# Start-up of the first row block: order of the Vector engine's layer-norm steps, the engine that makes the second half of the high rows, and the counts of rows_hi and rows_lo

A Trainium2 kernel in raw Bass, reviewed for correctness before it was run.

## The reference

~~~python
import numpy as np
import jax
import jax.numpy as jnp
def _softmax(x, axis=-1):
    return jax.nn.softmax(x, axis=axis)
def _gelu(x):
    return jax.nn.gelu(x, approximate=True)
def _silu(x):
    return jax.nn.silu(x)
def _sigmoid(x):
    return jax.nn.sigmoid(x)
def _layernorm(x, axis=-1, eps=1e-05):
    m = jnp.mean(x, axis=axis, keepdims=True)
    v = jnp.var(x, axis=axis, keepdims=True)
    return (x - m) / jnp.sqrt(v + eps)
def _scatter_add(tgt, idx, src, axis=0):
    return tgt.at[idx].add(src)
def _segment_sum(src, seg, n):
    return jax.ops.segment_sum(src, seg, n)
kernel_name = 'mk_recurrent_d1_jaxref_r4_507147'
def setup_inputs(seed: int=0):
    np.random.seed(seed)
    _w = jnp.asarray
    def _L0_attn_setup():
        import jax, jax.numpy as jnp
        import numpy as np
        import math
        NUM_RFS = 256
        DIM = 256
        OUT_DIM = 256
        B, S = (4, 512)
        def _rfs(xw, ab, AB, gs):
            dot_products = jnp.einsum('...d,rd->...r', xw, ab[:, None] * gs)
            correction = (0.5 * jnp.sum(xw * xw, axis=-1))[..., None] * (ab * ab)
            return 1.0 / math.sqrt(NUM_RFS) * AB * jnp.exp(dot_products - correction)
        key = jax.random.key(seed)
        k1, k2, k3, k4 = jax.random.split(key, 4)
        x = jax.random.normal(k1, (B, S, DIM), dtype=jnp.float32) * 0.03
        input_weights = jax.random.normal(k2, (OUT_DIM, DIM), dtype=jnp.float32) * 0.03
        xis = jax.random.uniform(k3, (NUM_RFS,), dtype=jnp.float32) * 0.5
        proj_matrix = jax.random.normal(k4, (NUM_RFS, DIM), dtype=jnp.float32)
        return {'x': x, 'input_weights': input_weights, 'xis': xis, 'proj_matrix': proj_matrix}
    _L0_attn_in = _L0_attn_setup()
    def _L0_ffn_setup():
        import jax, jax.numpy as jnp
        import numpy as np
        D_IN, D_HID = (256, 1024)
        def _ternary(key, shape):
            return jax.random.randint(key, shape, -1, 2).astype(jnp.float32)
        def _tlin(x, w, s):
            return jnp.einsum('bsi,oi->bso', x, w) * s
        key = jax.random.key(seed)
        ks = jax.random.split(key, 12)
        inv = lambda fan: 1.0 / np.sqrt(fan).astype(np.float32)
        return {'x': jax.random.normal(ks[0], (4, 512, D_IN), dtype=jnp.float32), 'w1_w': _ternary(ks[1], (D_HID, D_IN)), 'w1_s': jax.random.uniform(ks[2], (D_HID,), dtype=jnp.float32) * inv(D_IN), 'w2_w': _ternary(ks[3], (D_HID, D_IN)), 'w2_s': jax.random.uniform(ks[4], (D_HID,), dtype=jnp.float32) * inv(D_IN), 'h1_w': _ternary(ks[5], (D_HID, D_HID)), 'h1_s': jax.random.uniform(ks[6], (D_HID,), dtype=jnp.float32) * inv(D_HID), 'h2_w': _ternary(ks[7], (D_HID, D_HID)), 'h2_s': jax.random.uniform(ks[8], (D_HID,), dtype=jnp.float32) * inv(D_HID), 'w3_w': _ternary(ks[9], (D_IN, D_HID)), 'w3_s': jax.random.uniform(ks[10], (D_IN,), dtype=jnp.float32) * inv(D_HID)}
    _L0_ffn_in = _L0_ffn_setup()
    _d = {'L0_attn_x': _L0_attn_in['x'], 'L0_attn_input_weights': _L0_attn_in['input_weights'], 'L0_attn_xis': _L0_attn_in['xis'], 'L0_attn_proj_matrix': _L0_attn_in['proj_matrix'], 'L0_ffn_w1_w': _L0_ffn_in['w1_w'], 'L0_ffn_w1_s': _L0_ffn_in['w1_s'], 'L0_ffn_w2_w': _L0_ffn_in['w2_w'], 'L0_ffn_w2_s': _L0_ffn_in['w2_s'], 'L0_ffn_h1_w': _L0_ffn_in['h1_w'], 'L0_ffn_h1_s': _L0_ffn_in['h1_s'], 'L0_ffn_h2_w': _L0_ffn_in['h2_w'], 'L0_ffn_h2_s': _L0_ffn_in['h2_s'], 'L0_ffn_w3_w': _L0_ffn_in['w3_w'], 'L0_ffn_w3_s': _L0_ffn_in['w3_s']}
    _x0 = _d['L0_attn_x']
    _d['L0_attn_x'] = jax.random.normal(jax.random.fold_in(jax.random.key(seed), 1), (8, 1024, 256), dtype=_x0.dtype)
    del _x0
    return _d
def reference(L0_attn_x, L0_attn_input_weights, L0_attn_xis, L0_attn_proj_matrix, L0_ffn_w1_w, L0_ffn_w1_s, L0_ffn_w2_w, L0_ffn_w2_s, L0_ffn_h1_w, L0_ffn_h1_s, L0_ffn_h2_w, L0_ffn_h2_s, L0_ffn_w3_w, L0_ffn_w3_s):
    def _L0_attn_ref(x, input_weights, xis, proj_matrix):
        import jax, jax.numpy as jnp
        import numpy as np
        import math
        NUM_RFS = 256
        DIM = 256
        OUT_DIM = 256
        B, S = (4, 512)
        def _rfs(xw, ab, AB, gs):
            dot_products = jnp.einsum('...d,rd->...r', xw, ab[:, None] * gs)
            correction = (0.5 * jnp.sum(xw * xw, axis=-1))[..., None] * (ab * ab)
            return 1.0 / math.sqrt(NUM_RFS) * AB * jnp.exp(dot_products - correction)
        ab = xis
        AB = jnp.exp(xis)
        weights = _rfs(input_weights, ab, AB, proj_matrix)
        feats = _rfs(x, ab, AB, proj_matrix)
        return jnp.einsum('bsr,or->bso', feats, weights)
    def _L0_ffn_ref(x, w1_w, w1_s, w2_w, w2_s, h1_w, h1_s, h2_w, h2_s, w3_w, w3_s):
        import jax, jax.numpy as jnp
        import numpy as np
        D_IN, D_HID = (256, 1024)
        def _ternary(key, shape):
            return jax.random.randint(key, shape, -1, 2).astype(jnp.float32)
        def _tlin(x, w, s):
            return jnp.einsum('bsi,oi->bso', x, w) * s
        h = jax.nn.silu(_tlin(x, w1_w, w1_s)) * _tlin(x, w2_w, w2_s)
        h = jax.nn.gelu(_tlin(h, h1_w, h1_s), approximate=False)
        h = jax.nn.gelu(_tlin(h, h2_w, h2_s), approximate=False)
        return _tlin(h, w3_w, w3_s)
    x = L0_attn_x
    xn = _layernorm(x, axis=-1)
    s = _L0_attn_ref(xn, L0_attn_input_weights, L0_attn_xis, L0_attn_proj_matrix)
    g = _silu(_L0_ffn_ref(xn, L0_ffn_w1_w, L0_ffn_w1_s, L0_ffn_w2_w, L0_ffn_w2_s, L0_ffn_h1_w, L0_ffn_h1_s, L0_ffn_h2_w, L0_ffn_h2_s, L0_ffn_w3_w, L0_ffn_w3_s))
    x = x + s * g
    return x
_drawn_inputs = setup_inputs
def setup_inputs(seed=0):
    import zlib
    import numpy as np
    out = dict(_drawn_inputs(seed))
    spreads = {}
    factors = {}
    for name, (base, spread) in spreads.items():
        noise = np.random.default_rng([zlib.crc32(name.encode()), seed]).standard_normal(out[name].shape)
        drawn = base * np.exp(spread * noise) if base else spread * noise
        out[name] = jnp.asarray(drawn.astype(out[name].dtype))
    for name, factor in factors.items():
        out[name] = (out[name] * factor).astype(out[name].dtype)
    return out
~~~

## The kernel before

This version passed the check below.

Parts that the change does not touch are left out, as marked.

~~~python
from contextlib import ExitStack
import concourse.bass as bass
from concourse import mybir
P = 128
D = 256
H = 1024
R = 256
T = 512
NB = T // P
KD = D // P
KH = H // P
Q = KH // 2
RSQRT_SEED = float(0x5F3759DF)
ALU = mybir.AluOpType
ACT = mybir.ActivationFunctionType
F32 = mybir.dt.float32
F32R = mybir.dt.float32r
F16 = mybir.dt.float16
BF16 = mybir.dt.bfloat16
I32 = mybir.dt.int32
PIECES = ["A11", "A21", "A12", "A22", "S2", "S3", "S4", "S1"]
FAST = [("A11", "b11"), ("A12", "b21"), ("S2", "t2"), ("S1", "t1"), ("S3", "t3"), ("S4", "b22"), ("A22", "t4")]
SUMS = [("t1", "b12", "b11"), ("t2", "b22", "t1"), ("t3", "b22", "b12"), ("t4", "b21", "t2")]
NW = len(FAST)
RING = 11
RAW = 8
WEIGHTS = 2 * D * H + 2 * H * H + H * D
LOOK = 512
LOOKS = WEIGHTS // P // LOOK
LOOKS_A_TILE = 7
WARM = 14
POWER_X = 2.0 ** 18
POWER = [2.0 ** 17, 2.0 ** 12, 2.0 ** 9]
GATE_MAX, SQUARE_MAX, LEAST = 1.0 / 16.0, 1.0 / 32.0, 2.0 ** -9
W12 = [(0, 2), (2, 4), (4, 8)]
FOLD = [0, 1, 2, 4, 3, 4, 3, 4]
GATE = ["b11", "b21", "t2", "t1", "t3", "t4", "b22"]
SEVEN = 7
EIGHT = KH - SEVEN
FIRST_BANK, OTHER_BANK = (7, 5, 2, 3, 7, 0, 1), (4, 6, 0, 1, 5, 2, 3)
ROUNDS = [[(p, n) for p, n in ((0, i), (1, i), (2, i - 1), (3, i - 1)) if 0 <= n < len(GATE)] for i in range(len(GATE) + 1)]
ROUNDS[5] = ROUNDS[5][2:] + ROUNDS[5][:2]
ROWS_AT = {(1, 3): (0,), (2, 3): (1,), (3, 2): (2,), (3, 3): (3, 4), (4, 3): (5, 6), (5, 2): (7, 8), (5, 3): (9,), (6, 2): (10, 11),
# ... lines 44 to 46 left out
MORE = [[(p, n) for p in range(Q, SEVEN)] for n in range(len(GATE))]
TURN = {pn: i for i, pn in enumerate(sum(ROUNDS + MORE, []))}
TURNS = [("step", 0), ("round", 0), ("round", 1), ("round", 2), ("step", 1), ("round", 3), ("round", 4), ("mix", 0), ("round", 5),
         ("round", 6), ("mix", 1)]
GATED = {(m, j): i for i, (m, j) in enumerate([(0, 0), (0, 1), (1, 0), (1, 1), (7, 0), (2, 0), (2, 1), (3, 0), (3, 1), (7, 1),
                                               (4, 0), (5, 0), (6, 0), (4, 1), (5, 1), (6, 1)])}
PAIRS0 = [((6, 7), (4, 5), (2, 3))[n % 3] for n in range(2 * KH)]
PAIRS = [(4, 6), (4, 6)]
# ... lines 55 to 74 left out
def build(nc, x, win, proj, cols_in, w3s_in, wT, out):
    NH = x.shape[0] // T
    NT = NH // 2
    END = NT - 1
    with ExitStack() as ctx:
        def sb(name, shape, dt=F32):
            return ctx.enter_context(nc.sbuf_tensor(name, shape, dt))
        def sem(name):
            return ctx.enter_context(nc.semaphore(name))
# ... lines 84 to 101 left out
        PS = sb("PS", [P, 4, P])
        with ExitStack() as first:
            def sf(name, shape, dt=F32):
                return first.enter_context(nc.sbuf_tensor(name, shape, dt))
            with ExitStack() as before_f:
                early = before_f.enter_context(nc.sbuf_tensor("early", [P, 2 * Q, T], F32))
# ... lines 108 to 113 left out
            PT = sf("PT", [P, KD, R])
            WS = sf("WS", [P, KD, D])
# ... lines 116 to 134 left out
        ps = ctx.enter_context(nc.psum_tensor("ps", [P, 8, T], F32))
        hs = [nc.dram_tensor(f"hs{layer}", [Q, P, len(PIECES), T], F32).ap() for layer in range(2)]
        q_h = nc.dram_tensor("q_h", [NH, P, NB], F32).ap()
        z_h = nc.dram_tensor("z_h", [2, 4, 32, NB * KD, 4, 32], F32).ap()
        s_h = nc.dram_tensor("s_h", [NH, P, NB, D], F32).ap()
# ... lines 140 to 154 left out
        WF = side[:, 1024:1536].rearrange("p (a b) -> p a b", a=KD)
# ... lines 156 to 221 left out
        G_STATS = 2 * NB + 3 + 9 + NB
        SCALED, COPIED, SQUARES = 0, 2, 4
        NORMS, SQUARED_XIS, ROW, SUM, AMPS = 0, 2, 3, 4, 6
# ... lines 225 to 233 left out
            return (2 * t + L) * Q + m + 1
        def n_sum(t, L, i, g):
            return (2 * t + L) * 8 + 2 * i + g + 1
        def n_gate(h, m):
            t, j = h // 2, h % 2
            if t == 0:
                return KH * j + m + 1
            return 2 * KH * t + GATED[m, j] + 1
        def n_gate_both(h, m):
            return max(n_gate(h, m), n_gate(h, m + 1))
        def n_step(t, n):
            return n + 1 if t == 0 else 2 * KH + 2 * EIGHT * (t - 1) + n + 1
        def n_seven(t, p):
            return SEVEN * (t - 1) + p + 1
        def n_third(t, p):
            return (SEVEN + 1 - p % 2) // 2 * (t - 1) + p // 2 + 1
        def n_turn(t, p, n):
            return len(TURN) * (t - 1) + TURN[p, n] + 1
        def n_down(t, n, b):
            return (4 * t + n) * NB + b + 1
        def n_rows_hi(h):
            return 2 * h + 1 if h < 2 else h + 2
        def n_rows_lo(h):
            return 2 * h + 3 if h < 2 else h + 4
        def n_feat(h):
            return 2 * h + 2 if h < 2 else h + 3
        def n_norm(h):
            return h + 1 if h < 2 else 2 + h // 2
        def n_y(h):
            return h ^ 1 if h < NH - 2 else NH - 2
        def n_x(h):
            return 16 * ((h + 1) // 2)
        pieces = [(t, L, w, k) for t in range(NT) for L in range(2) for w in range(NW) for k in range(Q)]
        def comes_raw(n):
            t, L, w, _ = pieces[n]
            return t == 0 and FAST[w][0][0] == "A" and (L, w) != (1, NW - 1)
        ring_count = [0] * RING
        fed = []
        for n in range(len(pieces)):
            if comes_raw(n):
                fed.append((d_first[n], 16) if n < RAW else (d_first[n // 2 % 12], 48))
            else:
                ring_count[n % RING] += 16
                fed.append((d_ring[n % RING], ring_count[n % RING]))
        def used(n):
# ... lines 279 to 287 left out
        ORDER = [("b11", 0, 0), ("b22", 1, 1), ("b12", 1, 0), ("b21", 0, 1)]
        ORDER_END = [("b22", 1, 1), ("b12", 1, 0), ("b11", 0, 0), ("b21", 0, 1)]
        LAST = {"b11": 0, "b22": 1, "b12": 2, "b21": 3}
# ... lines 291 to 331 left out
        def _(e):
            on = Once(e)
            def load_x(h):
# ... lines 335 to 337 left out
                elif h >= 4:
                    on.wait_ge(seven_mm, 7 * (h // 2 - 1))
                e.dma_start(xin[j][:, :, :], x_h[h]).then_inc(d_x[j], 16)
            def norms_out(h):
                j = h % 2
# ... lines 343 to 380 left out
            for part in range(2):
                e.dma_start(xin[0][:, 2 * part:2 * part + 2, :], x_h[0][:, 2 * part:2 * part + 2, :]).then_inc(d_x0[part], 16)
            e.dma_start(cols[:, :], cols_in).then_inc(d_cols, 16)
            on.wait_ge(d_x0[1], 16)
            load_x(1)
            e.dma_start(pj, proj.rearrange("(a p) d -> p a d", p=P)).then_inc(d_pj, 16)
            e.dma_start(wi, win.rearrange("(a p) d -> p a d", p=P)).then_inc(d_wi, 16)
            for t in range(NT):
# ... lines 389 to 395 left out
                else:
# ... lines 397 to 399 left out
                    else:
                        on.wait_ge(seven_mm, 7 * t)
                        e.dma_start(xin[0][:, :, :], x_h[h0]).then_inc(d_x[0], 16)
                    store_y(h0 - 1)
                    load_res(h0 - 2)
# ... lines 405 to 444 left out
            for b in range(NB):
                if b < 2:
                    on.wait_ge(pool_end, b + 1)
                else:
                    on.wait_ge(end_out, b)
                e.dma_start(o_h[NH - 2][:, b, :], xin[0][:, b, :]).then_inc(d_out, 16)
            on.wait_ge(flag_set, 1)
            value = e.value_load(flag)
# ... lines 453 to 456 left out
        def _(e):
# ... lines 458 to 604 left out
            for b in range(2):
                on.wait_ge(end_y, b + 1)
                on.wait_ge(d_x[0], 16 * NT)
                e.tensor_tensor(xin[0][:, b, :], xin[0][:, b, :], y_of(NH - 2)[:, b, :], ALU.add).then_inc(pool_end, 1)
            on.wait_ge(flag_set, 1)
            value = e.value_load(flag)
# ... lines 611 to 653 left out
        def _(e):
            on = Once(e)
            def turn_rows(h, banks):
                j = h % 2
                for b in range(NB):
                    on.wait_ge(xn, NB * h + b + 1)
                    for kd in range(KD):
                        tr = e.transpose(ps[:, banks[kd], b * P:(b + 1) * P], xin[j][:, b, kd * P:(kd + 1) * P], ident[:, :])
                        if b == NB - 1:
                            tr.then_inc(rows_turned, 1)
            def turn_first_rows():
                for b in range(NB):
# ... lines 666 to 668 left out
                    if b % 2:
                        tr.then_inc(rows_turned, 1)
            def turn_own(dst, src, blk):
                for b in range(KD):
# ... lines 673 to 684 left out
                    on.wait_ge((silu, gated)[i], (n_step(t, was), n_gate(*step_of(t, was)))[i])
                elif t:
                    on.wait_ge((g_c12, g_silu0)[n], n_seven(t, i))
            def gate_step(t, n, g):
                h, m = step_of(t, n)
                pair = (PAIRS if t else PAIRS0)[n]
                on.wait_ge(rows_hi, n_rows_hi(h))
                if t == 0:
                    for i in range(2):
                        on.wait_ge(d_w12[i][w12_part(m)], 16)
                gate_banks_free(t, n, 0)
                if g:
                    on.wait_ge(rows_lo, n_rows_lo(h))
                gate_product(pair[0], w1, h, m, g, True, False)
                gate_banks_free(t, n, 1)
                gate_product(pair[1], w2, h, m, g, True, False)
                on.wait_ge(rows_lo, n_rows_lo(h))
                gate_product(pair[0], w1, h, m, 1 - g, False, True).then_inc(gate_mm, 1)
                gate_product(pair[1], w2, h, m, 1 - g, False, True).then_inc(gate_mm, 1)
            def first_steps():
                for part in range(2):
                    on.wait_ge(*((rows_hi, 1), (rows_lo, 1))[part])
                    here = slice(part * T // 2, (part + 1) * T // 2)
                    for m in range(2):
                        for i, w in enumerate((w1, w2)):
                            on.wait_ge(d_w12[i][w12_part(m)], 16)
                            for k in range(KD):
                                e.matmul(ps[:, PAIRS0[m][i], here], w[:, k, m * P:(m + 1) * P], xT_hi[0][:, k, here], start=k == 0, stop=False,
                                         skip_group_check=True)
                on.wait_ge(rows_lo, n_rows_lo(0))
                for m in range(2):
                    for i, w in enumerate((w1, w2)):
                        for k in range(KD):
                            mm = e.matmul(ps[:, PAIRS0[m][i], :], short(w[:, k, m * P:(m + 1) * P]), xT_lo[0][:, k, :], start=False,
                                          stop=k == KD - 1, skip_group_check=True)
                        mm.then_inc(gate_mm, 1)
            def first_free(t, bank):
                if bank == 7:
                    on.wait_ge(c_sum["b12"], n_block(t - 1, 1, Q - 1))
                elif bank >= 4:
                    on.wait_ge(seven_sum, 7 * (t - 1) + {5: 1, 4: 5, 6: 6}[bank])
                else:
                    on.wait_ge(scaled_y, 2 * n_y(2 * t - 1 - (bank < 2)) + 1 + bank % 2)
            def gate_seven(t, turn, lows):
                on.wait_ge(wsum_made, 4)
                for h in (2 * t, 2 * t + 1):
                    on.wait_ge(rows_hi, n_rows_hi(h))
                    on.wait_ge(rows_lo, n_rows_lo(h))
                T_hi, T_lo = slots_hi[(t - 1) % 2], slots_lo[(t - 1) % 2]
                for p, n, g, begun in [(p, n, (lows, 1 - lows)[g], g) for g in range(2) for p, n in turn]:
# ... lines 735 to 832 left out
            def seven(t, i):
                A, B, E = (ps[:, bank, :] for bank in (4, 5, 6))
# ... lines 835 to 952 left out
        def general_scalar(e, on):
            for h in range(NH):
                for kd in range(KD):
                    on.wait_ge(g_turned, KD * h + kd + 1)
                    e.activation(gxT[:, kd, :], ps[:, kd, :], ACT.Identity).then_inc(g_xT, 1)
                for m in range(KH):
                    on.wait_ge(g_gate, KH * h + m + 1)
                    if m:
                        on.wait_ge(g_gated, KH * h + m)
                    e.activation(gstage[:, :], ps[:, 2 + 2 * (m % 2), :], ACT.Silu, scale=whole_col(0, m)).then_inc(g_silu, 1)
                for L in range(2):
                    for m in range(KH):
                        on.wait_ge(g_layer, KH * (2 * h + L) + m + 1)
                        e.activation(gact[1 - L][:, m, :], ps[:, 2 + m % 4, :], ACT.Gelu, scale=whole_col(2 + L, m)).then_inc(g_gelu, 1)
                on.wait_ge(g_scaled, NB * (h + 1))
                e.activation(gy[:, :, :], gy[:, :, :], ACT.Silu).then_inc(g_silu_y, 1)
        @block.scalar
        def _(e):
            on = Once(e)
            def rows_high(h):
                on.wait_ge(turned_f, 2 * h + 2)
                e.activation(xT_hi[h % 2][:, :, :], xTf[h % 2][:, :, :], ACT.Identity, scale=POWER_X).then_inc(rows_hi, 1)
            def gate_silu(t, n):
                h, m = step_of(t, n)
                on.wait_ge(gate_mm, 2 * n_step(t, n) - 1)
                if n >= 2:
                    on.wait_ge(gated, n_gate(*step_of(t, n - 2)))
                e.activation(stage[n % 2][:, :], ps[:, (PAIRS if t else PAIRS0)[n][0], :], ACT.Silu, scale=scale_col(0, m)).then_inc(silu, 1)
            def gate_seven(t, turn):
                for p, n in turn:
                    A = ps[:, FIRST_BANK[p], :]
# ... lines 984 to 986 left out
                    if n == 0:
                        on.wait_ge(t_lo, 2 * t)
                        e.activation(c11, A, ACT.Identity).then_inc(g1_kept, 1)
                    elif n == 2:
                        if p >= Q:
                            on.wait_ge(gated, n_gate(2 * t, p - Q))
                        e.activation(c12, A, ACT.Identity).then_inc(g2_kept, 1)
                    elif n == 4 and p % 2 == 0:
                        if p == SEVEN - 1:
                            on.wait_ge(pool_out, NB * (n_y(2 * t - 1) + 1))
                        elif p >= Q:
                            on.wait_ge(gated, n_gate(2 * t + 1, p - Q))
                        e.activation(c22, A, ACT.Identity).then_inc(g3_kept, 1)
            def gate_silus(t, part, ps_):
                for p in ps_:
                    _, _, c21, c22 = seven_places(t, p)
                    if part == 0:
# ... lines 1004 to 1006 left out
                        elif p >= Q:
                            on.wait_ge(gated, n_gate(2 * t + 1, p - 2))
                        e.activation(c21, ps[:, FIRST_BANK[p], :], ACT.Silu, scale=scale_col(0, p)).then_inc(g_silu0, 1)
                    else:
                        on.wait_ge(g_c22, n_seven(t, p))
                        e.activation(c22, c22, ACT.Silu, scale=scale_col(0, p)).then_inc(g_silu1, 1)
            def rows_sums_high(t):
                here = slots_hi[t % 2]
                on.wait_ge(row_sum, 4 * t + 4)
                on.wait_ge(down_mm, n_down(t, place_of(t, "b22"), NB - 1))
                e.activation(here[:, 0:2, :], rows[:, 2:4, :], ACT.Identity, scale=POWER_X).then_inc(t_hi, 1)
                e.activation(here[:, 2:4, :], late_sums(t), ACT.Identity, scale=POWER_X).then_inc(t_hi, 1)
            def high(t, L, w, g):
                name = FAST[w][1]
# ... lines 1021 to 1033 left out
                i = (t + L + w) % 2
                e.activation(both(slots_hi[i], g), both(quad[at[t][L][name]], g), ACT.Identity, scale=POWER[L]).then_inc(hi, 1)
            def high_last(t, name, g):
                i = last_slot(t, name)
# ... lines 1038 to 1045 left out
                else:
                    on.wait_ge(prod, n_prod(t, 1, {"b22": 5, "b12": 6}[name], Q - 1))
                e.activation(both(slots_hi[i], g), both(quad[at[t][2][name]], g), ACT.Identity, scale=POWER[2]).then_inc(last_hi, 1)
            def mixed_out(t, h, banks):
                j = h % 2
                for i in range(2):
# ... lines 1052 to 1054 left out
                    else:
                        on.wait_ge(pool_y, NB * (n_y(h - 2) + 1))
                        on.wait_ge(d_s[j], 16 * (h // 2))
                    e.activation(pair_rows(s[j], i), ps[:, banks[i], :], ACT.Identity).then_inc(mixed, 1)
            def features(t, j):
                on.wait_ge(seven_sum, 7 * (t - 1) + (5, 7)[j])
# ... lines 1061 to 1065 left out
            def block_out(t, L, name, m, kept):
# ... lines 1067 to 1069 left out
                on.wait_ge(c_sum[name], n_block(t, L, m))
                e.activation(q[:, m, :], q[:, m, :], ACT.Gelu, scale=col).then_inc(gelu[name], 1)
            def product_out(t, L, w, m):
                v, b11, b21, t1 = (at[t][L][n] for n in ("v", "b11", "b21", "t1"))
# ... lines 1074 to 1076 left out
                if w == 0:
                    e.activation(quad[v][:, m, :], here, ACT.Identity).then_inc(p1_kept, 1)
                elif w == 2:
                    e.activation(quad[b11][:, m, :], here, ACT.Identity).then_inc(u2_kept, 1)
                elif w == 4:
                    e.activation(quad[t1][:, m, :], here, ACT.Identity).then_inc(u3_kept, 1)
                elif w == 6:
                    e.activation(quad[b21][:, m, :], here, ACT.Gelu, scale=scale_col(2 + L, Q + m)).then_inc(gelu["b21"], 1)
                before_w, before_m = (w, m - 1) if m else (w - 1, Q - 1)
                if before_w == 1:
# ... lines 1087 to 1091 left out
            def look(i):
# ... lines 1093 to 1095 left out
                on.wait_ge(look_step, i)
                if part == 0:
                    e.activation(v, v, ACT.Abs).then_inc(look_step, 1)
                elif part == 1:
                    e.activation(signs[:, :], v, ACT.Sign, accum_out=tally[:, 2 * n:2 * n + 1]).then_inc(look_step, 1)
                elif part == 2:
                    e.activation(v, v, ACT.Sign, bias=1.0, scale=-1.0).then_inc(look_step, 1)
                else:
                    e.activation(signs[:, :], v, ACT.Abs, accum_out=tally[:, 2 * n + 1:2 * n + 2]).then_inc(look_step, 1)
            def seven_out(t, i):
                A = ps[:, 4, :]
                place = at[t + 1][0]["v"]
                on.wait_ge(seven_mm, 7 * t + i + 1)
                if i == 0:
                    on.wait_ge(last_lo, n_last(t, LAST["b22"], 1))
                    e.activation(quad[place][:, 0, :], A, ACT.Identity).then_inc(seven_kept, 1)
                elif i == 2:
                    e.activation(quad[place][:, KD, :], A, ACT.Identity).then_inc(seven_kept, 1)
                elif i == 4:
                    e.activation(quad[place][:, KD + 1, :], A, ACT.Identity).then_inc(seven_kept, 1)
            for part in range(2):
                on.wait_ge(stat, (2, 4)[part])
                on.wait_ge(const, 3)
                e.activation(sm[:, 0, 2 * part:2 * part + 2], mv[:, 2 * part:2 * part + 2, 1], ACT.Sqrt, bias=eps[:, :]).then_inc(root, 1)
            on.wait_ge(d_cols, 16)
            for begin, end, power in ((0, 16, POWER_X), (16, 24, POWER[0]), (24, 32, POWER[1])):
                e.activation(cols_s[:, begin:end], cols[:, begin:end], ACT.Copy, scale=1.0 / power).then_inc(cols_scaled, 1)
            on.wait_ge(rows_turned, 1)
            e.activation(xT_hi[0][:, :, 0:T // 2], ps[:, 0:2, 0:T // 2], ACT.Identity, scale=POWER_X).then_inc(rows_hi, 1)
            on.wait_ge(cols_scaled, 3)
            for t in range(NT):
                h0, h1 = 2 * t, 2 * t + 1
                for m in range(KH if t == 0 else 0):
                    if t == 0 and m == 1:
                        on.wait_ge(d_pj, 16)
                        for a in range(KD):
                            e.activation(pj[:, a, :], pj[:, a, :], ACT.Copy, scale=xis[:, a:a + 1]).then_inc(own_act, 1)
                    if t == 0 and m == 3:
                        on.wait_ge(own_turned, 2)
                        e.activation(PT[:, :, :], ps[:, 0, :].rearrange("p (a b) -> p a b", a=2), ACT.Identity).then_inc(own_act, 1)
                        on.wait_ge(own_turned, 4)
                        e.activation(wt, ps[:, 1, :].rearrange("p (a b) -> p a b", a=2), ACT.Identity).then_inc(own_act, 1)
                        on.wait_ge(d_wi, 16)
                        for a in range(KD):
                            e.activation(WF[:, 0, :], wi[:, a, :], ACT.Square, accum_out=ssw[:, a:a + 1]).then_inc(own_act, 1)
                            on.wait_ge(own_act, SQUARES + a + 1)
                    if t == 0 and m == 6:
                        for kd in range(KD):
                            on.wait_ge(rows_turned, 3 + kd)
                            e.activation(xT_hi[1][:, kd, :], ps[:, kd, :], ACT.Identity, scale=POWER_X).then_inc(rows_hi, 1)
                    gate_silu(t, m)
                if t:
# ... lines 1148 to 1170 left out
                if t == 0:
                    e.activation(amp[:, 0, :], xis, ACT.Exp).then_inc(own_amp, 1)
                    for r in range(KD):
# ... lines 1174 to 1176 left out
                        on.wait_ge(own_vec, AMPS + 2)
                        e.activation(WS[:, r, :], WF[:, r, :], ACT.Copy, scale=amp[:, 2, r:r + 1]).then_inc(own_made, 1)
                    on.wait_ge(d_fold[1], 16)
                    for n in range(2 * KD):
# ... lines 1181 to 1278 left out
        def _(e):
            on = Once(e)
            stats = [0]
            def step(made):
                made.then_inc(stat, 1)
                stats[0] += 1
                return stats[0]
            def first_means(part):
                on.wait_ge(d_x0[part], 16)
                e.bn_stats(st[:, 2 * part, :], xin[0][:, 2 * part, :])
                return step(e.bn_stats(st[:, 2 * part + 1, :], xin[0][:, 2 * part + 1, :]))
            def first_aggregate(part, after):
                on.wait_ge(stat, after)
                e.bn_aggr(mv[:, 2 * part, :], st[:, 2 * part, :])
                return step(e.bn_aggr(mv[:, 2 * part + 1, :], st[:, 2 * part + 1, :]))
# ... lines 1294 to 1296 left out
            def first_square(part, after):
                y, u = (sm[:, i, 2 * part:2 * part + 2] for i in (1, 2))
                on.wait_ge(stat, after)
                return step(e.scalar_tensor_tensor(out=u, in0=y, scalar=-0.5, in1=y, op0=ALU.mult, op1=ALU.mult))
            def first_times(part, after):
                u = sm[:, 2, 2 * part:2 * part + 2]
                on.wait_ge(stat, after)
                return step(e.scalar_tensor_tensor(out=u, in0=mv[:, 2 * part:2 * part + 2, 1], scalar=1e-5, in1=u, op0=ALU.add, op1=ALU.mult))
            def first_better(part, after):
                y, u = (sm[:, i, 2 * part:2 * part + 2] for i in (1, 2))
                on.wait_ge(stat, after)
                return step(e.scalar_tensor_tensor(out=y, in0=u, scalar=1.5, in1=y, op0=ALU.add, op1=ALU.mult))
            def normalise(h, b, after):
                j = h % 2
                i = NB * j + b
                on.wait_ge(stat, after)
                e.tensor_scalar(xin[j][:, b, :], xin[j][:, b, :], mv[:, i, 0:1], sm[:, 1, i:i + 1], ALU.subtract, ALU.mult).then_inc(xn, 1)
            def means(h, b):
                j = h % 2
# ... lines 1316 to 1319 left out
            def aggregate(n0, n1):
                on.wait_ge(stat, stats[0])
                for i in range(n0, n1):
                    step(e.bn_aggr(mv[:, i, :], st[:, i, :]))
            def seed(n0, n1):
                var, y = (sm[:, i, n0:n1] for i in (0, 1))
                on.wait_ge(stat, stats[0])
                step(e.tensor_scalar(var, mv[:, n0:n1, 1], 1e-5, None, ALU.add))
                on.wait_ge(stat, stats[0])
                step(e.tensor_scalar(y.bitcast(I32), var.bitcast(I32), 1, None, ALU.logical_shift_right))
                on.wait_ge(stat, stats[0])
# ... lines 1331 to 1339 left out
            def norms(h, n0, n1):
                y, q = (sm[:, i, n0:n1] for i in (1, 3))
                on.wait_ge(stat, stats[0])
                if h >= 2:
                    for j in range(2):
                        on.wait_ge(d_qout[j], 16 * (h // 2))
                step(e.tensor_tensor(q, mv[:, n0:n1, 1], y, ALU.mult))
                on.wait_ge(stat, stats[0])
                e.scalar_tensor_tensor(out=q, in0=q, scalar=-0.5 * D, in1=y, op0=ALU.mult, op1=ALU.mult).then_inc(norm, 1)
            def next_rows(h0, i):
# ... lines 1350 to 1382 left out
            def split_rows(h):
                j = h % 2
                on.wait_ge(rows_hi, n_rows_hi(h))
                e.scalar_tensor_tensor(out=xT_lo[j][:, :, :], in0=xTf[j][:, :, :], scalar=POWER_X, in1=xT_hi[j][:, :, :].bitcast(F32),
                                       op0=ALU.mult, op1=ALU.subtract).then_inc(rows_lo, 1)
            def gate(t, n):
                h, m = step_of(t, n)
# ... lines 1390 to 1484 left out
            def sizes_of_scales():
                e.tensor_tensor(sizes[:, 4:36], cols[:, 0:32], cols[:, 0:32], ALU.mult).then_inc(odd_count, 1)
                on.wait_ge(odd_count, 1)
                for begin, most in ((0, GATE_MAX), (16, SQUARE_MAX)):
                    e.tensor_scalar(tally[:, 2 * LOOKS + begin:2 * LOOKS + begin + 16], sizes[:, 4 + begin:20 + begin], most ** 2,
                                    None, ALU.is_gt).then_inc(odd_count, 1)
                e.reduce_sum(sizes[:, 0:4], sizes[:, 4:36].rearrange("p (l m) -> p l m", l=4), mybir.AxisListType.X).then_inc(odd_count, 1)
                on.wait_ge(odd_count, 4)
                e.tensor_scalar(tally[:, 2 * LOOKS + 32:2 * LOOKS + 36], sizes[:, 0:4], LEAST ** 2, None, ALU.is_lt).then_inc(odd_count, 1)
            def sums_of_rows(t):
                h0, h1 = 2 * t + 2, 2 * t + 3
# ... lines 1496 to 1507 left out
            def seven(t, i):
                B, A, E = (ps[:, bank, :] for bank in (5, 4, 6))
# ... lines 1510 to 1521 left out
                    exponent(0, 0, q[0, 0])
                elif i == 4:
                    on.wait_ge(seven_kept, 3 * t + 3)
                    e.tensor_tensor(q[1, 1], E, q[1, 1], ALU.add).then_inc(seven_sum, 1)
                    on.wait_ge(seven_sum, 7 * t + 3)
                    exponent(1, 1, q[1, 1])
                elif i == 5:
                    exponent(1, 0, A)
                elif i == 6:
                    e.tensor_tensor(q[0, 1], E, q[0, 1], ALU.add).then_inc(seven_sum, 1)
                    on.wait_ge(seven_sum, 7 * t + 6)
                    exponent(0, 1, q[0, 1])
            def scale_y(h):
                t, j = h // 2, h % 2
                n = 3 if j == 0 else 2 if t < END else 1
                on.wait_ge(own_vec, AMPS + 3)
                for i in range(2):
                    on.wait_ge(down_mm, n_down(t, n, 2 * i + 1))
                    e.tensor_tensor(y_rows(h, i).rearrange("p (a b) -> p a b", a=2), ps[:, 2 * j + i, :].rearrange("p (a b) -> p a b", a=2),
                                    w3c[:, :, :].to_broadcast([P, 2, D]), ALU.mult).then_inc(scaled_y, 1)
            a0 = first_aggregate(0, first_means(0))
            a1 = first_means(1)
            a1 = first_aggregate(1, a1)
            a0 = first_inverse(0)
            a0 = first_square(0, a0)
            a1 = first_inverse(1)
            a0 = first_times(0, a0)
            a1 = first_square(1, a1)
            a0 = first_better(0, a0)
            a1 = first_times(1, a1)
            normalise(0, 0, a0)
            a1 = first_better(1, a1)
            normalise(0, 1, a0)
            normalise(0, 2, a1)
            normalise(0, 3, a1)
            norms(0, 0, NB)
            on.wait_ge(rows_turned, 2)
            e.tensor_scalar(xT_hi[0][:, :, T // 2:T], ps[:, 2:4, 0:T // 2], POWER_X, None, ALU.mult).then_inc(rows_lo, 1)
            for part in range(2):
                here = slice(part * T // 2, (part + 1) * T // 2)
                on.wait_ge(*((rows_hi, 1), (rows_lo, 1))[part])
                e.scalar_tensor_tensor(out=xT_lo[0][:, :, here], in0=ps[:, 2 * part:2 * part + 2, 0:T // 2], scalar=POWER_X,
                                       in1=xT_hi[0][:, :, here].bitcast(F32), op0=ALU.mult, op1=ALU.subtract).then_inc(rows_lo, 1)
            for kd in range(KD):
                e.tensor_copy(xTf[0][:, kd, :].rearrange("p (a b) -> p a b", a=2), ps[:, kd:kd + 3:2, 0:T // 2]).then_inc(turned_f, 1)
            for t in range(NT):
                h0, h1 = 2 * t, 2 * t + 1
                for m in range(KH if t == 0 else 0):
                    if t == 0:
                        for i in range(3 * m - 1, 3 * m + 2):
                            if 0 <= i < 10:
                                second_rows(i)
                        if m == 2:
                            on.wait_ge(own_act, SQUARES + KD)
                            for b in range(KD):
                                e.tensor_scalar(QBw[:, b, :], ssw[:, b:b + 1].to_broadcast([P, P]), -0.5, None, ALU.mult).then_inc(own_vec, 1)
                            on.wait_ge(d_cols, 16)
                            e.tensor_tensor(ab2[:, :], xis, xis, ALU.mult).then_inc(own_vec, 1)
                        elif m == 4:
                            on.wait_ge(own_turned, 5)
                            e.tensor_copy(qw, ps[:, 1, 0:D]).then_inc(own_vec, 1)
                            on.wait_ge(own_vec, ROW + 1)
                            on.wait_ge(own_vec, SQUARED_XIS + 1)
                            on.wait_ge(own_dots, KD)
                            for r in range(KD):
                                e.scalar_tensor_tensor(out=WF[:, r, :], in0=qw, scalar=ab2[:, r:r + 1], in1=ps[:, 0, r * D:(r + 1) * D],
                                                       op0=ALU.mult, op1=ALU.add).then_inc(own_vec, 1)
                        elif m == 6:
                            for kd in range(KD):
                                on.wait_ge(rows_hi, 2 + kd)
                                e.scalar_tensor_tensor(out=xT_lo[1][:, kd, :], in0=ps[:, kd, :], scalar=POWER_X, in1=xT_hi[1][:, kd, :].bitcast(F32),
                                                       op0=ALU.mult, op1=ALU.subtract).then_inc(rows_lo, 1)
                        elif m == 7:
                            for kd in range(KD):
                                e.tensor_copy(xTf[1][:, kd, :], ps[:, kd, :]).then_inc(turned_f, 1)
                    gate(t, m)
                if t:
                    scale_y(h0 - 2)
                    for turn in ROUNDS:
                        gate_seven(t, turn)
                    gate_block(t, 0)
                    gate_block(t, 1)
                    gate(t, 0)
                    gate_seven(t, MORE[1])
                    gate_block(t, 2)
                    gate_block(t, 3)
                    gate(t, 1)
                    gate_seven(t, MORE[4])
                    low(t, 0, 0, 0)
                    low(t, 0, 0, 1)
                    gate_seven(t, MORE[6])
# ... lines 1613 to 1622 left out
                if t == 0:
                    on.wait_ge(own_amp, 1)
                    e.tensor_scalar(amp[:, 1, :], amp[:, 0, :], 1.0 / 16.0, None, ALU.mult).then_inc(own_vec, 1)
                    on.wait_ge(own_vec, AMPS + 1)
                    e.tensor_tensor(amp[:, 2, :], amp[:, 1, :], amp[:, 1, :], ALU.mult).then_inc(own_vec, 1)
                    on.wait_ge(d_w3s, 16)
                    e.tensor_scalar(w3c[:, 0, :], w3c[:, 0, :], 1.0 / POWER[2], None, ALU.mult).then_inc(own_vec, 1)
                    for n in range(2 * KD):
                        j, r = n // KD, n % KD
# ... lines 1632 to 1708 left out
                for n in range(4):
# ... lines 1710 to 1723 left out
                    if t == END and n == 1:
                        on.wait_ge(silu_y, n_y(h1) + 1)
                        on.wait_ge(mixed, 2 * h1 + 2)
                        gated_all = step(e.tensor_tensor(y_of(h1), y_of(h1), s[1][:, :, :], ALU.mult))
                        on.wait_ge(stat, gated_all)
                        on.wait_ge(d_res, 16 * (n_y(h1) + 1))
                        e.tensor_tensor(res[:, :, :], res[:, :, :], y_of(h1), ALU.add).then_inc(end_out, 1)
# ... lines 1731 to 1738 left out
            def end_added(b):
                on.wait_ge(end_y, b + 1)
                on.wait_ge(d_x[0], 16 * NT)
                e.tensor_tensor(xin[0][:, b, :], xin[0][:, b, :], y_of(NH - 2)[:, b, :], ALU.add).then_inc(end_out, 1)
            end_scaled(0)
            end_scaled(1)
# ... lines 1745 to 1756 left out
def kernel(**inputs):
# ... lines 1758 to 1776 left out
    t = {k: nc.dram_tensor(k, v.shape, mybir.dt.from_np(v.dtype), kind="ExternalInput").ap()
         for k, v in arrays.items()}
    out = nc.dram_tensor("out_0", arrays["in_x"].shape, F32, kind="ExternalOutput").ap()
# ... lines 1780 to 1784 left out
~~~

## The change

The change shortens the path from the first load of x to the first gate matmuls. The Vector engine works on the first half's inverse root while the second half's statistics are still being gathered, so the first two blocks are normalised earlier. The high part of the second half is now made by the Scalar engine, like that of the first half. The Vector engine then only subtracts to get the low parts. The numbering of `rows_hi` and `rows_lo` follows the new producers.

~~~diff
--- before.py
+++ after.py
@@ -251,11 +251,11 @@
             return len(TURN) * (t - 1) + TURN[p, n] + 1
         def n_down(t, n, b):
             return (4 * t + n) * NB + b + 1
         def n_rows_hi(h):
-            return 2 * h + 1 if h < 2 else h + 2
+            return 2 * h + 2 if h < 2 else h + 3
         def n_rows_lo(h):
-            return 2 * h + 3 if h < 2 else h + 4
+            return 2 * h + 2 if h < 2 else h + 3
         def n_feat(h):
             return 2 * h + 2 if h < 2 else h + 3
         def n_norm(h):
             return h + 1 if h < 2 else 2 + h // 2
@@ -702,9 +702,9 @@
                 gate_product(pair[0], w1, h, m, 1 - g, False, True).then_inc(gate_mm, 1)
                 gate_product(pair[1], w2, h, m, 1 - g, False, True).then_inc(gate_mm, 1)
             def first_steps():
                 for part in range(2):
-                    on.wait_ge(*((rows_hi, 1), (rows_lo, 1))[part])
+                    on.wait_ge(rows_hi, part + 1)
                     here = slice(part * T // 2, (part + 1) * T // 2)
                     for m in range(2):
                         for i, w in enumerate((w1, w2)):
                             on.wait_ge(d_w12[i][w12_part(m)], 16)
@@ -1113,16 +1113,18 @@
                     e.activation(quad[place][:, KD, :], A, ACT.Identity).then_inc(seven_kept, 1)
                 elif i == 4:
                     e.activation(quad[place][:, KD + 1, :], A, ACT.Identity).then_inc(seven_kept, 1)
             for part in range(2):
-                on.wait_ge(stat, (2, 4)[part])
+                on.wait_ge(stat, (2, 7)[part])
                 on.wait_ge(const, 3)
                 e.activation(sm[:, 0, 2 * part:2 * part + 2], mv[:, 2 * part:2 * part + 2, 1], ACT.Sqrt, bias=eps[:, :]).then_inc(root, 1)
             on.wait_ge(d_cols, 16)
             for begin, end, power in ((0, 16, POWER_X), (16, 24, POWER[0]), (24, 32, POWER[1])):
                 e.activation(cols_s[:, begin:end], cols[:, begin:end], ACT.Copy, scale=1.0 / power).then_inc(cols_scaled, 1)
             on.wait_ge(rows_turned, 1)
             e.activation(xT_hi[0][:, :, 0:T // 2], ps[:, 0:2, 0:T // 2], ACT.Identity, scale=POWER_X).then_inc(rows_hi, 1)
+            on.wait_ge(rows_turned, 2)
+            e.activation(xT_hi[0][:, :, T // 2:T], ps[:, 2:4, 0:T // 2], ACT.Identity, scale=POWER_X).then_inc(rows_hi, 1)
             on.wait_ge(cols_scaled, 3)
             for t in range(NT):
                 h0, h1 = 2 * t, 2 * t + 1
                 for m in range(KH if t == 0 else 0):
@@ -1539,28 +1541,29 @@
                     on.wait_ge(down_mm, n_down(t, n, 2 * i + 1))
                     e.tensor_tensor(y_rows(h, i).rearrange("p (a b) -> p a b", a=2), ps[:, 2 * j + i, :].rearrange("p (a b) -> p a b", a=2),
                                     w3c[:, :, :].to_broadcast([P, 2, D]), ALU.mult).then_inc(scaled_y, 1)
             a0 = first_aggregate(0, first_means(0))
-            a1 = first_means(1)
-            a1 = first_aggregate(1, a1)
+            on.wait_ge(d_x0[1], 16)
+            e.bn_stats(st[:, 2, :], xin[0][:, 2, :])
             a0 = first_inverse(0)
             a0 = first_square(0, a0)
+            a1 = step(e.bn_stats(st[:, 3, :], xin[0][:, 3, :]))
+            a0 = first_times(0, a0)
+            a1 = first_aggregate(1, a1)
+            a0 = first_better(0, a0)
+            normalise(0, 0, a0)
             a1 = first_inverse(1)
-            a0 = first_times(0, a0)
+            normalise(0, 1, a0)
             a1 = first_square(1, a1)
-            a0 = first_better(0, a0)
             a1 = first_times(1, a1)
-            normalise(0, 0, a0)
             a1 = first_better(1, a1)
-            normalise(0, 1, a0)
             normalise(0, 2, a1)
             normalise(0, 3, a1)
             norms(0, 0, NB)
-            on.wait_ge(rows_turned, 2)
-            e.tensor_scalar(xT_hi[0][:, :, T // 2:T], ps[:, 2:4, 0:T // 2], POWER_X, None, ALU.mult).then_inc(rows_lo, 1)
             for part in range(2):
                 here = slice(part * T // 2, (part + 1) * T // 2)
-                on.wait_ge(*((rows_hi, 1), (rows_lo, 1))[part])
+                on.wait_ge(rows_turned, part + 1)
+                on.wait_ge(rows_hi, part + 1)
                 e.scalar_tensor_tensor(out=xT_lo[0][:, :, here], in0=ps[:, 2 * part:2 * part + 2, 0:T // 2], scalar=POWER_X,
                                        in1=xT_hi[0][:, :, here].bitcast(F32), op0=ALU.mult, op1=ALU.subtract).then_inc(rows_lo, 1)
             for kd in range(KD):
                 e.tensor_copy(xTf[0][:, kd, :].rearrange("p (a b) -> p a b", a=2), ps[:, kd:kd + 3:2, 0:T // 2]).then_inc(turned_f, 1)
@@ -1587,9 +1590,9 @@
                                 e.scalar_tensor_tensor(out=WF[:, r, :], in0=qw, scalar=ab2[:, r:r + 1], in1=ps[:, 0, r * D:(r + 1) * D],
                                                        op0=ALU.mult, op1=ALU.add).then_inc(own_vec, 1)
                         elif m == 6:
                             for kd in range(KD):
-                                on.wait_ge(rows_hi, 2 + kd)
+                                on.wait_ge(rows_hi, 3 + kd)
                                 e.scalar_tensor_tensor(out=xT_lo[1][:, kd, :], in0=ps[:, kd, :], scalar=POWER_X, in1=xT_hi[1][:, kd, :].bitcast(F32),
                                                        op0=ALU.mult, op1=ALU.subtract).then_inc(rows_lo, 1)
                         elif m == 7:
                             for kd in range(KD):
~~~

## The check

The check is the build for the chip, then a run in the instruction-level simulator with its race detector on. The run must end, and the outputs must be finite and agree with the reference within bounds. The ways it can end:

A. it passes
B. a data race: two accesses to the same memory (SBUF, PSUM or DRAM) that nothing orders, a PSUM bank conflict among them
C. a semaphore race: a wait that different increments can meet, or an increment or clear that is not ordered with a wait and can change what the wait sees
D. deadlock or hang: instructions wait on each other for ever, whether the build finds the cycle, the simulator stops, or the run times out
E. NaN or inf turns up in an output or on the way
F. wrong values: finite, but they differ from the reference by more than the check allows
G. a read of memory that was never written or still holds another tile's data, or an access out of bounds
H. the build refuses the kernel: no space, an operand or instruction that the hardware rules do not allow, or a check of the builder such as low-precision accumulation
I. the chip stops the program with an error

## The review, before the run

**`stat` counts.** `first_inverse` is left out; it is taken to wait on `root` and make one step. The new order gives these values:
- `first_means(0)` 1, `first_aggregate(0)` 2, `first_inverse(0)` 3, `first_square(0)` 4.
- `bn_stats` of block 3 is 5, `first_times(0)` 6, `first_aggregate(1)` 7, `first_better(0)` 8.
- `first_inverse(1)` 9, `first_square(1)` 10, `first_times(1)` 11, `first_better(1)` 12.

The Scalar engine's `(2, 7)[part]` therefore names the two aggregations exactly. The total is still 12, so later waits on `stats[0]` or on fixed totals do not move.

Each `after` argument names its true producer. `first_times(0)` waits for 4, `first_aggregate(1)` for 5 and `first_better(0)` for 6. `normalise(0, 0)` and `normalise(0, 1)` wait for 8, and blocks 2 and 3 wait for 12.

The `bn_stats` of block 2 has no increment of its own. It comes before the one that raises 5 on the same in-order engine, the pairing the old `first_means` used.

**Cycle through `root`.** Vector reaches 7 only after `root` 1, which Scalar gives after `stat` 2. Scalar then waits for 7 and gives `root` 2, which `first_inverse(1)` needs. Nothing closes a loop.

**Scalar's new wait on `rows_turned` 2.** The transposes of blocks 2 and 3 need `xn` 4, which needs only `root` 2, already issued. `norms(0, 0, NB)` waits for nothing from Scalar at `h` 0. `first_steps` holds no transposes, so both halves are turned before it starts.

**`rows_hi`.** Only Scalar raises it in the visible code: 1 and 2 for `h` 0, 3 and 4 in the `m == 6` branch, then one per `rows_high`. `n_rows_hi` gives 2, 4, 5, 6 and so on, which matches. Vector's `3 + kd` at `m == 6` meets 3 and 4.

**`rows_lo`.** Only Vector raises it: 1 and 2, then 3 and 4, then one per `split_rows`. `n_rows_lo` gives 2, 4, 5, 6 and so on. The old extra increment went away together with the `tensor_scalar`.

**`xT_hi[0]`, second half.** Scalar writes it. TensorE reads it behind `on.wait_ge(rows_hi, part + 1)` and later behind `n_rows_hi(0)`, now 2. Vector reads it behind the same `part + 1` wait.

**PSUM banks 0 to 3.** The first half lies in banks 0 and 1 and the second in 2 and 3, as the `tensor_copy` source `ps[:, kd:kd + 3:2, 0:T // 2]` confirms.
- Vector's subtraction of part 0 may overlap Scalar's read of banks 2 and 3; the banks differ.
- Part 1 waits for `rows_hi` 2, so the two engines never share a bank.
- The copies that mix banks 0/2 and 1/3 come after that wait.
- `first_steps` writes banks 6, 7, 4 and 5.
- Later TensorE writes to banks 0 to 3 already had to be ordered after Vector's copies. Those copies now follow Scalar's reads through `rows_hi` 2, and TensorE also waits for `rows_hi` 2 directly.

**`mv`, `sm`, `st`.** Scalar's second square root reads `mv[:, 2:4, 1]` after 7 and writes `sm[:, 0, 2:4]`. Vector meanwhile touches columns 0:2 of rows 1 and 2, and `xin[0]`. These are disjoint. In-place normalisation of blocks 2 and 3 follows both of their statistics.

**Numerics and legality.** The second half uses the same Identity activation with `scale=POWER_X`, shape and output as the first half, which passed. The low part subtracts whatever high part was written, so a rounding difference between engines cancels. No new operand form appears.

**Least trusted place.** The left-out parts of the TensorE, Pool and Sync streams could hold a literal `rows_hi` or `rows_lo` number. An old literal `rows_lo` 3 would now name the first low part of `h` 1, giving a stall. An old literal `rows_hi` 2 would be met early. Every visible user goes through the helper functions or was edited, and the diff includes the one literal in the loop, `2 + kd`.

Chances: A 89%, B 3%, C 1%, D 4%, E 0.5%, F 1.5%, G 0.5%, H 0.3%, I 0.2%.

Forecast: A

## The result

The version passed the check. It also gave the right result on a Trainium2 chip.

## An earlier try

An earlier version of this change failed with a data race:

~~~text
RaceCondition: Single-core race (core 0)
READ(mv) without proper synchronization with prior op WRITE(mv) which is DVE instruction #10, but this READ is only synchronized with DVE instructions through #9.
Prior Instruction I-16728 : DVE BNStatsAggregate wait:S[stat]>=5 out=[dt.float32@mv_set+4:[[16, 128], [1, 2]]] in=[dt.float32@st_set+12:[[48, 128], [1, 6]]] 
Current Instruction I-12961 : ACT Activation wait:S[stat]>=6 out=[dt.float32@sm_set+2:[[32, 128], [1, 2]]] in=[dt.float32@mv_set+5:[[16, 128], [2, 2]], dt.float32@eps_set:[[1, 128], [1, 1]], 1, 0] func=ActivationFunctionType.Sqrt  update:S[root]++1
~~~

From that version to this one:

~~~diff
--- before.py
+++ after.py
@@ -1108,19 +1108,19 @@
                 on.wait_ge(seven_mm, 7 * t + i + 1)
                 if i == 0:
                     on.wait_ge(last_lo, n_last(t, LAST["b22"], 1))
                     e.activation(quad[place][:, 0, :], A, ACT.Identity).then_inc(seven_kept, 1)
                 elif i == 2:
                     e.activation(quad[place][:, KD, :], A, ACT.Identity).then_inc(seven_kept, 1)
                 elif i == 4:
                     e.activation(quad[place][:, KD + 1, :], A, ACT.Identity).then_inc(seven_kept, 1)
             for part in range(2):
-                on.wait_ge(stat, (2, 6)[part])
+                on.wait_ge(stat, (2, 7)[part])
                 on.wait_ge(const, 3)
                 e.activation(sm[:, 0, 2 * part:2 * part + 2], mv[:, 2 * part:2 * part + 2, 1], ACT.Sqrt, bias=eps[:, :]).then_inc(root, 1)
             on.wait_ge(d_cols, 16)
             for begin, end, power in ((0, 16, POWER_X), (16, 24, POWER[0]), (24, 32, POWER[1])):
                 e.activation(cols_s[:, begin:end], cols[:, begin:end], ACT.Copy, scale=1.0 / power).then_inc(cols_scaled, 1)
             on.wait_ge(rows_turned, 1)
             e.activation(xT_hi[0][:, :, 0:T // 2], ps[:, 0:2, 0:T // 2], ACT.Identity, scale=POWER_X).then_inc(rows_hi, 1)
             on.wait_ge(rows_turned, 2)
             e.activation(xT_hi[0][:, :, T // 2:T], ps[:, 2:4, 0:T // 2], ACT.Identity, scale=POWER_X).then_inc(rows_hi, 1)
~~~

## Which parts matter

Each of these was run through the same check:

- the change without its part at lines 706 to 706 (from `on.wait_ge(*((rows_hi, 1), (rows_lo, 1))[part])`) of the kernel before: failed with a data race ("RaceCondition: Single-core race (core 0) / READ(xT_hi0) without proper synchronization with prior op WRITE(xT_hi0) which is Activation instruction #7, but this READ is only synchronized with Activation instructions through #6. / Prior Instruction I-12970 : ACT Activation wait:S[rows_turned]>=2 out=[dt.float32r@xT_hi0_set+256:[[1024, 128], [512, 2], [1, 256]]] in=[dt.float32@ps_set+1024:[[4096, 128], [512, 2], [1, 256]], 0, 262144, 0] func=ActivationFunctionType.Identity  update:S[rows_hi]++1")
- the change without its part at lines 1117 to 1117 (from `on.wait_ge(stat, (2, 4)[part])`) of the kernel before: read memory that it had not written, or went out of bounds ("RuntimeError: Attempt to read data for sbuf tensor mv (id: 20) accessed memory that's uninitialized")
- the change without its part at lines 1558 to 1591 (from `on.wait_ge(rows_turned, 2)`) of the kernel before: failed with a data race ("PsumBankConflict: PSUM bank conflict (core 0): Activation READ(ps) and the earlier DVE READ(ps) both use PSUM bank 2, partitions 0-31, and nothing orders them: the earlier instruction is DVE instruction #23 and engine Activation is only synchronized with DVE instructions through #20. Two engines may not access one 2048-byte PSUM bank within the same 32-partition quadrant at the same time, reads included and whether or not their bytes overlap (here partitions 0-127 on DVE and 0-127 on Activation): the bank is one single-ported RAM per partition and the ha")

## Why

**The `stat` number of the second square root.** In the new order, `first_means(0)` raises 1, `first_aggregate(0)` 2, `first_inverse(0)` 3, `first_square(0)` 4 and `bn_stats` of block 3 raises 5. Then `first_times(0)` raises 6 and `first_aggregate(1)` 7. The line `on.wait_ge(stat, (2, 7)[part])` therefore names the aggregation that completes `mv` for blocks 2 and 3.

Two runs fix this number.
- With 6, the earlier try raced. Value 6 belongs to `first_times(0)`, the ninth Vector instruction when counted from the first `bn_stats`. The report says "only synchronized with DVE instructions through #9", and instruction #10 is the `bn_aggr` of block 2 (`st_set+12`, two strides of six).
- With the old 4, which is now `first_square(0)`, Scalar read `mv` before it was written at all.

The `wait:S[stat]>=5` in the race report also shows that `first_inverse`, whose body is left out, makes one step.

**TensorE's read of the second half of `xT_hi[0]`.** Scalar now writes it and raises `rows_hi` to 2. TensorE reads it behind `on.wait_ge(rows_hi, part + 1)`. The old form waited on `rows_lo` 1 for part 1. That value now means only that the low part of the first half is done.

The run with the old line raced as this predicts. TensorE was synchronised through Activation #6 and the write is #7. Counted in code order, the two square roots are 1 and 2, the three `cols_s` scalings 3 to 5, the first high half 6 and the second 7.

**PSUM banks 2 and 3.** Scalar reads `ps[:, 2:4, 0:T // 2]`. Vector's first read of these banks is the subtraction for part 1, which comes after `on.wait_ge(rows_hi, part + 1)`. Part 0's subtraction reads banks 0 and 1, which Scalar has left once `rows_hi` is 1. The copies into `xTf[0]`, which mix the banks, come later on Vector.

With this part left out, Vector's old `tensor_scalar` stayed beside Scalar's new activation. The checker reported a conflict on bank 2. Counting the Vector instructions, #20 is `normalise(0, 3)`, to which `rows_turned` 2 reaches back through the transposes, and #23 is that `tensor_scalar`. Both accesses are reads, and two engines reading one bank already count as a conflict.

**The helper numbers.** `rows_hi` now gives 2 for `h` 0, 4 for `h` 1, then 5, 6 and so on. `rows_lo` gives the same values, since Vector lost one increment and Scalar gained one. `n_rows_hi`, `n_rows_lo` and `3 + kd` match these counts.

An old `n_rows_lo(0)` of 3 would close a cycle by reading (not run). TensorE's `first_steps` waits for `rows_lo` 3 before its first `gate_mm` increment. Vector makes that value in its `m == 6` branch, behind `rows_hi` 3. Scalar gives `rows_hi` 3 only after `gate_silu(t, 0)`, which waits for `gate_mm` 1. An old `n_rows_hi(1)` of 3 could let TensorE begin a step of `h` 1 that has `g` 0 with only `kd` 0 written (not run).

**What the evidence does not settle.** No run removed the helper numbers alone, or the Vector waits for part 1 alone. That `2 + kd` had to become `3 + kd` is not isolated either. No timing is given, so whether the start-up became shorter is open.

## On a chip

The result states that the chip also gave the right values, so for this run the question is closed. The check reports unordered accesses of two engines to one PSUM bank, as the third run shows; on a chip such a pair can collide. The Trainium skill (PSUM — Partial Sum Buffer) says that colliding reads can return wrong data near the edge of the overlap even without the error; here the `rows_hi` waits in the code keep the two readers apart.

## The review in hindsight

The review was right, and the count of `stat` decided it: "The Scalar engine's `(2, 7)[part]` therefore names the two aggregations exactly." The earlier try differs from this version in that number alone, and the review's list gives 6 to `first_times(0)`, which is the gap the race report shows.

Its other two main steps were also borne out. It placed TensorE's read of the second half behind `part + 1`, and the run with the old wait raced there. It closed the bank question with "Part 1 waits for `rows_hi` 2, so the two engines never share a bank", and the run that kept Vector's old read met a conflict on bank 2.

It said openly that `first_inverse` was taken to make one step; the `wait:S[stat]>=5` in the tool's report bears that out. Its remaining doubt, a literal old number in a part left out, is answered by the pass.

## What to carry to other kernels

When steps that share one counting semaphore are reordered, recount every value and check each literal wait on another engine against the instruction that now raises that value; one too low raced here, and the old value read unwritten memory. When a product moves from one engine to another, move every reader's wait to the new producer's semaphore, and remove the old producer's access as well. Two engines that only read one PSUM bank in the same 32-partition quadrant still need an order between them.
